# A change to a kernel

A Trainium2 kernel in raw Bass. Each change is traced through the code before it is run; then its result is given, and at the end why.

## The inputs

From the reference program:

~~~python
kernel_name = 'mk_gnn_resnorm_d4_gnn_r32_8e0280'
~~~

The reference program's inputs, by name, type and shape:

~~~text
x: float32 [3125, 256]
src: int32 [53125]
dst: int32 [53125]
edge_attr_128: float32 [53125, 128]
edge_type_16: int32 [53125]
L0_gnn_W1: float32 [256, 128]
L0_gnn_a1: float32 [1, 256]
L0_gnn_W2: float32 [256, 128]
L0_gnn_a2: float32 [1, 256]
L1_gnn_relvectors: float32 [16, 256]
L1_gnn_w_ih: float32 [768, 256]
L1_gnn_w_hh: float32 [768, 256]
L1_gnn_b_ih: float32 [768]
L1_gnn_b_hh: float32 [768]
L2_gnn_W: float32 [256, 256]
L2_gnn_b: float32 [256]
L2_gnn_mag_w: float32 [1, 256]
L2_gnn_mag_b: float32 [1]
L2_gnn_attn_w: float32 [1, 512]
L3_gnn_Wq1: float32 [256, 256]
L3_gnn_bq1: float32 [256]
L3_gnn_Wk1: float32 [256, 256]
L3_gnn_bk1: float32 [256]
L3_gnn_Wv1: float32 [256, 256]
L3_gnn_bv1: float32 [256]
L3_gnn_We1: float32 [128, 256]
L3_gnn_be1: float32 [256]
L3_gnn_Ws1: float32 [256, 256]
L3_gnn_bs1: float32 [256]
L3_gnn_Wq2: float32 [256, 256]
L3_gnn_bq2: float32 [256]
L3_gnn_Wk2: float32 [256, 256]
L3_gnn_bk2: float32 [256]
L3_gnn_Wv2: float32 [256, 256]
L3_gnn_bv2: float32 [256]
L3_gnn_We2: float32 [128, 256]
L3_gnn_be2: float32 [256]
L3_gnn_Ws2: float32 [256, 256]
L3_gnn_bs2: float32 [256]
~~~

## The kernel

This version passes the check below. Parts that the changes do not touch are left out, as marked.

~~~python
from contextlib import ExitStack
import concourse.bass as bass
from concourse import mybir
F32 = mybir.dt.float32
I32 = mybir.dt.int32
BF16 = mybir.dt.bfloat16
ALU = mybir.AluOpType
ACT = mybir.ActivationFunctionType
AX = mybir.AxisListType.X
P = 128
N, F = 3125, 256
E = 53125
# ... lines 13 to 22 left out
ET = 440
# ... lines 24 to 26 left out
HB = 8
NH = ET // HB
# ... lines 29 to 31 left out
LHW = 260
KVW = 256 + LHW
BIG = 1.0e30
H3, C3 = 4, 64
# ... lines 36 to 44 left out
def graph_layers(nc, a, out):
    ctx = ExitStack()
    with ctx:
# ... lines 48 to 90 left out
        pen = sb("pen", [H3 * NB, NBT, P], BF16)
        contn = sb("contn", [H3 * NB, NBT, P], BF16)
# ... lines 93 to 110 left out
        def bc_last(ap, n):
            return ap.unsqueeze(2).broadcast_to([P, GRP, n])
# ... lines 113 to 138 left out
        def start_up():
# ... lines 140 to 145 left out
            with ExitStack() as scope:
# ... lines 147 to 173 left out
                with nc.Block() as block:
# ... lines 175 to 219 left out
                    def _(dve):
# ... lines 221 to 228 left out
                        step(nc.vector.tensor_tensor(pick[:, :, :], few.unsqueeze(1).broadcast_to([P, NT - 1, NT - 1]),
                                                     few.unsqueeze(2).broadcast_to([P, NT - 1, NT - 1]), ALU.is_equal))
# ... lines 231 to 261 left out
                        step(nc.vector.tensor_tensor(less_t[:, :, :], bc[:, 0:NT].unsqueeze(1).broadcast_to([TP, J, NT]),
                                                     tv[:, :].unsqueeze(2).broadcast_to([TP, J, NT]), ALU.is_le))
                        step(nc.vector.tensor_reduce(per_t[:, 0, :], less_t[:, :, :], AX, ALU.add))
                        step(nc.vector.tensor_tensor(less_t[:, :, :], less_t[:, :, :], bc[:, NT:2 * NT].unsqueeze(1).broadcast_to([TP, J, NT]), ALU.mult))
# ... lines 266 to 271 left out
                        for n in range(2):
                            for lr in range(2):
                                step(nc.vector.tensor_tensor(wprod[:, :, :], w0[:, :, n * P:(n + 1) * P], bc_a[:, 2 * n + lr, :].unsqueeze(1).broadcast_to([P, 2, P]), ALU.mult))
# ... lines 275 to 288 left out
                        step(nc.vector.scalar_tensor_tensor(by_tile, per_t[:, 0, :].unsqueeze(2).broadcast_to([TP, J, P]), -float(P), by_tile, ALU.mult, ALU.add))
# ... lines 290 to 339 left out
                    def _(act):
                        act.dma_start(w0[:, :, 0:P], a["L0_gnn_W1"].rearrange("(k p) f -> p k f", p=P)).then_inc(ld_w, 16)
                        act.dma_start(w0[:, :, P:F], a["L0_gnn_W2"].rearrange("(k p) f -> p k f", p=P)).then_inc(ld_w, 16)
                        for n, name in enumerate(("L0_gnn_a1", "L0_gnn_a2")):
                            act.dma_start(bc_a[:, 2 * n:2 * n + 2, :].rearrange("p a c -> p (a c)"), a[name].broadcast_to([P, F])).then_inc(ld_w, 16)
# ... lines 345 to 388 left out
        def aggregate0():
# ... lines 390 to 394 left out
            R, per = H3 * NB, NBT * P // 2
# ... lines 396 to 402 left out
            with ExitStack() as scope:
# ... lines 404 to 408 left out
                with nc.Block() as block:
# ... lines 410 to 417 left out
                    def _(sp):
                        def segments(part):
                            if part == 0:
# ... lines 421 to 423 left out
                                for h in range(H3):
                                    sp.dma_start(dB[h * NB:(h + 1) * NB, :, :], lo_tab[:].rearrange("(b i e) -> i b e", i=NB, e=P)).then_inc(d_in, 16)
                            elif part == 1:
# ... lines 427 to 429 left out
                            elif part == 2:
                                sp.wait_ge(c_out, 32)
                                for h in range(H3):
# ... lines 433 to 435 left out
                            elif part == 3:
# ... lines 437 to 439 left out
                            elif part == 4:
# ... lines 441 to 443 left out
                        for g in range(NH):
                            if g >= 4:
                                sp.wait_ge(oht_ready, g - 3)
                            sp.dma_start(lo_b[:, g % 4, :], lo_tab[g * HB * P:(g + 1) * HB * P].unsqueeze(0).broadcast_to([P, HB * P])).then_inc(lo_in[g % 4], 16)
# ... lines 448 to 451 left out
                    def _(dve):
                        step = Chain(dve, dv)
                        def one_hots(g):
# ... lines 455 to 460 left out
                            nc.vector.tensor_tensor(oh[:, g % 2, :, :], iota_n[:, :].unsqueeze(1).broadcast_to([P, HB, P]),
                                                    dlocT[:, g * HB:(g + 1) * HB].unsqueeze(2).broadcast_to([P, HB, P]), ALU.is_equal).then_inc(oh_ready, 1)
# ... lines 463 to 481 left out
                        def segments(part):
                            if part == 0:
# ... lines 484 to 490 left out
                            elif part == 1:
                                dve.wait_ge(d_in, 16 * H3)
                                step(nc.vector.tensor_tensor(cB[:, :, 1:P], dB[:, :, 1:P], dB[:, :, 0:P - 1], ALU.is_equal))
                            elif part == 2:
                                dve.wait_ge(c_in, 16 * 2 * H3)
# ... lines 496 to 498 left out
                            elif part == 3:
                                nc.vector.tensor_reduce(all_c[:, 0, :], cB[:, :, :], AX, ALU.min)
                            elif part == 4:
# ... lines 502 to 504 left out
                            elif part == 5:
# ... lines 506 to 509 left out
                        for g in range(NH):
                            if g + 1 < NH:
                                logits(g + 1)
                            add_windows(g)
                            if g + 2 < NH:
                                one_hots(g + 2)
                            at = {10: 0, 12: 1, 22: 2, 23: 3, 24: 4, 30: 5}.get(g)
# ... lines 517 to 519 left out
                    def _(act):
                        for g in range(NH):
# ... lines 522 to 525 left out
                            for u in range(HB):
                                for h in range(2):
                                    part = grow[:, s0 + u, h * P:(h + 1) * P]
                                    last = nc.scalar.activation(part, part, ACT.Copy, scale=grow[:, s0 + u, F + h:F + h + 1])
                                last.then_inc(rows_ready, 1)
                    @block.tensor
                    def _(pe):
# ... lines 533 to 542 left out
                        for g in range(NH):
                            if g + 1 < NH:
# ... lines 545 to 553 left out
        def finish0():
# ... lines 555 to 557 left out
            with ExitStack() as scope:
# ... lines 559 to 565 left out
                with nc.Block() as block:
# ... lines 567 to 572 left out
                    def _(dve):
                        step = Chain(dve, dv)
                        def shares(i):
# ... lines 576 to 580 left out
                            step(nc.vector.tensor_tensor(r.rearrange("p n (h c) -> p n h c", h=2), group(acc, i)[:, :, 0:F].rearrange("p n (h c) -> p n h c", h=2),
                                                         rden.unsqueeze(3).broadcast_to([P, GRP, 2, P]), ALU.mult))
# ... lines 583 to 640 left out
                    def _(sp):
# ... lines 642 to 645 left out
                        for n in range(2):
                            sp.dma_start(bc_a2[:, n, :], a["L2_gnn_attn_w"][:, n * F:(n + 1) * F].broadcast_to([P, F])).then_inc(ld_x, 16)
                        sp.dma_start(bc_b2[:, 0:F], a["L2_gnn_b"].unsqueeze(0).broadcast_to([P, F])).then_inc(ld_x, 16)
                        sp.dma_start(bc_b2[:, F:F + 1], a["L2_gnn_mag_b"].unsqueeze(0).broadcast_to([P, 1])).then_inc(ld_x, 16)
# ... lines 650 to 652 left out
                        sp.dma_start(bc_t[:, :], a["L1_gnn_b_ih"].unsqueeze(0).broadcast_to([P, 768])).then_inc(ld_x, 16)
                        sp.dma_start(bc_b[:, :], a["L1_gnn_b_hh"].unsqueeze(0).broadcast_to([P, 768])).then_inc(ld_x, 16)
# ... lines 655 to 665 left out
        def aggregate1():
# ... lines 667 to 674 left out
            with ExitStack() as scope:
# ... lines 676 to 683 left out
                with nc.Block() as block:
# ... lines 685 to 692 left out
                    def _(sp):
                        for g in range(NH + 1):
                            if g < NH:
# ... lines 696 to 709 left out
                        sp.wait_ge(at_taken, 2 * NH + 1)
                        for u in range(2):
                            sp.wait_ge(aT_out[u], (NH + 1 - u) // 2 * 16)
# ... lines 713 to 717 left out
                    def _(dve):
                        def one_hots(g):
# ... lines 720 to 722 left out
                            nc.vector.tensor_tensor(oh[:, g % 2, :, :], iota_n[:, :].unsqueeze(1).broadcast_to([P, HB, P]),
                                                    dlocT[:, g * HB:(g + 1) * HB].unsqueeze(2).broadcast_to([P, HB, P]), ALU.is_equal)
                            nc.vector.tensor_tensor(grow[:, s0:s0 + HB, F:AC], iota_r[:, :].unsqueeze(1).broadcast_to([P, HB, NREL]),
                                                    typT[:, g * HB:(g + 1) * HB].unsqueeze(2).broadcast_to([P, HB, NREL]), ALU.is_equal).then_inc(oh_ready, 1)
# ... lines 727 to 735 left out
                        def score_weights(n):
                            step(nc.vector.tensor_tensor(wprod[:, :, :], w2T[:, :, 0:F], bc_a2[:, n, :].unsqueeze(1).broadcast_to([P, 2, F]), ALU.mult))
# ... lines 738 to 749 left out
                        for g in range(NH):
                            if g + 1 < NH:
# ... lines 752 to 758 left out
                    def _(act):
# ... lines 760 to 766 left out
                        for g in range(NH):
                            if g + 1 < NH:
# ... lines 769 to 773 left out
                            if g + 1 < NH:
                                take_transposed(g + 1, 1)
                        act.wait_ge(at_ready, 2 * NH + 1)
                        act.wait_ge(aT_out[0], (NH + 1) // 2 * 16)
                        nc.scalar.copy(aT[:, 0, 0:P], PS[6][:, 0:P]).then_inc(at_taken, 1)
                    @block.tensor
                    def _(pe):
# ... lines 781 to 803 left out
                        for g in range(NH):
                            pe.wait_ge(oh_ready, g + 1)
                            for u in range(HB):
# ... lines 807 to 811 left out
                                if u % 4 == 3 and g + 1 < NH:
# ... lines 813 to 818 left out
                                if g == NH - 1 and u == 3:
                                    pe.wait_ge(fix_in, 16)
                                    pe.wait_ge(at_taken, 2 * NH)
                                    nc.tensor.transpose(PS[6][:, 0:P], afix[:, :], ident[:, :]).then_inc(at_ready, 1)
            gathers_done(ET, RA)
        def finish1():
# ... lines 825 to 831 left out
            with ExitStack() as scope:
# ... lines 833 to 836 left out
                u_rows = held(scope, "u_f1", [P, GRP, F])
                acc_zero = sem("f1_acc_zero")
                with nc.Block() as block:
# ... lines 840 to 919 left out
                    def _(dve):
# ... lines 921 to 930 left out
                        for i in range(NG):
                            g, nn, u = gates[:, i % 2, :, :], rows[:, i % 2, :, :], u_rows[:, :, :]
# ... lines 933 to 1035 left out
        PAIRS = ET // 2
        LAG = 12
        STEPS = PAIRS + LAG + 1
# ... lines 1039 to 1041 left out
        def softmax_at(p):
            b, k = (p // 8 - 1, p % 8) if p < PAIRS else (NBT - 1, p - PAIRS)
            return (b, k) if b >= 0 and k < 4 else None
        class RunningSoftmax:
# ... lines 1046 to 1070 left out
            def pe(self, pe, b, part, scores_ready, count):
                R, one = self.R, ident[0:1, 0:1]
                if part == 0:
# ... lines 1074 to 1078 left out
                elif part == 1:
                    pe.wait_ge(self.run_ready, b + 1)
                    nc.tensor.transpose(self.ends, self.run[:, P - 1:P], ident[0:R, 0:R]).then_inc(self.ends_in, 1)
                elif part == 2:
                    pe.wait_ge(self.car_ready, b + 1)
                    nc.tensor.transpose(self.car, self.rowC[:, 0, :], one).then_inc(self.car_in, 1)
                elif part == 3:
                    pe.wait_ge(self.tot_ready, b + 1)
                    nc.tensor.transpose(self.firsts, self.tot[:, 0:1], ident[0:R, 0:R]).then_inc(self.firsts_in, 1)
                elif part == 4:
                    pe.wait_ge(self.back_ready, b + 1)
                    nc.tensor.transpose(self.back, self.rowC[:, 1, :], one).then_inc(self.back_in, 1)
                elif part == 6:
# ... lines 1092 to 1096 left out
            def act(self, act, b, part):
                if part == 4:
# ... lines 1099 to 1102 left out
            def dve(self, dve, step, b, part):
# ... lines 1104 to 1107 left out
                if part == 0:
                    dve.wait_ge(self.x_in, b + 1)
                    nc.vector.tensor_tensor_scan(self.run[:, :], keep, self.x, -BIG, ALU.add, ALU.max).then_inc(self.run_ready, 1)
                elif part == 1:
# ... lines 1112 to 1118 left out
                elif part == 2:
# ... lines 1120 to 1126 left out
                elif part == 3:
# ... lines 1128 to 1140 left out
                elif part == 4:
# ... lines 1142 to 1145 left out
                elif part == 5:
# ... lines 1147 to 1150 left out
        def aggregate2():
# ... lines 1152 to 1155 left out
            with ExitStack() as scope:
# ... lines 1157 to 1161 left out
                sm = RunningSoftmax(scope, "s2", 1, -1.0e9)
                def weighed(c):
                    return tiles_of(c) if c >= 0 else 0
                with nc.Block() as block:
# ... lines 1166 to 1173 left out
                    def _(sp):
                        for g in range(NH):
                            if g >= 4:
                                sp.wait_ge(oht_ready, g - 3)
                            sp.dma_start(lo_b[:, g % 4, :], lo_tab[g * HB * P:(g + 1) * HB * P].unsqueeze(0).broadcast_to([P, HB * P])).then_inc(lo_in[g % 4], 16)
                    @block.vector
                    def _(dve):
# ... lines 1181 to 1186 left out
                        def one_hots(g):
                            if g >= 2:
                                dve.wait_ge(products, (g - 1) * HB)
                            nc.vector.tensor_tensor(oh[:, g % 2, :, :], iota_n[:, :].unsqueeze(1).broadcast_to([P, HB, P]),
                                                    dlocT[:, g * HB:(g + 1) * HB].unsqueeze(2).broadcast_to([P, HB, P]), ALU.is_equal).then_inc(oh_ready, 1)
                        def scores(g):
                            s0, b, i = g * HB % R2, g * HB // NB, g * HB % NB
                            al = sm.al[:, b % 2, 0, i:i + HB]
# ... lines 1195 to 1199 left out
                        def take_weights(b):
                            dve.wait_ge(sm.w_in, b + 1)
                            if b >= 2:
                                dve.wait_ge(rows_ready, (b - 1) * NB)
                            if b >= 1:
                                dve.wait_ge(sm.rescaled, b)
                            nc.vector.tensor_copy(sm.fm[:, :], sm.fm_in)
                            nc.vector.tensor_copy(w[:, b % 2, :], sm.w).then_inc(sm.w_taken, 1)
                        def rescale(c, block_of_first):
                            dve.wait_ge(sm.w_taken, c + 1)
                            if c > 0:
                                dve.wait_ge(added, c * NB)
                            part = acc[:, ds(block_of_first, 1), 0:F + 1].rearrange("p a c -> p (a c)")
                            nc.vector.tensor_tensor(part, part, sm.fm[:, :].broadcast_to([P, F + 1]), ALU.mult).then_inc(sm.rescaled, 1)
                            dve.wait_ge(sm.rescaled, c + 1)
# ... lines 1215 to 1220 left out
                        sm.begin().then_inc(zeroed, 1)
# ... lines 1222 to 1224 left out
                        for b in range(SLOTS):
                            c = b - 2
                            for j in range(8):
# ... lines 1228 to 1231 left out
                                if 1 <= b <= NBT:
                                    sm.dve(dve, step, b - 1, j)
# ... lines 1234 to 1236 left out
                                if j % 4 == 1 and g + 1 < NH:
                                    places(g + 1)
                                gc = 2 * c + j // 4
                                if j % 4 == 1 and 0 <= gc + 1 < NH and c >= 0:
                                    one_hots(gc + 1)
                                if j % 4 == 3 and g < NH:
# ... lines 1243 to 1247 left out
                    def _(act):
                        for b in range(SLOTS):
                            c = b - 2
                            if c >= 0:
                                act.wait_ge(sm.w_taken, c + 1)
                            for j in range(8):
# ... lines 1254 to 1257 left out
                                if 1 <= b <= NBT:
                                    sm.act(act, b - 1, j)
                    @block.tensor
                    def _(pe):
# ... lines 1262 to 1270 left out
                        for b in range(SLOTS):
                            c = b - 2
                            for j in range(8):
                                if 1 <= b <= NBT:
                                    sm.pe(pe, b - 1, j, sums_done, min(NH, 2 * b))
                                g = 2 * b + j // 4
                                if j % 4 == 2 and g < NH:
# ... lines 1278 to 1288 left out
        class Projection:
# ... lines 1290 to 1301 left out
            def load(self, sp):
                for n, letter in enumerate("qkvs"):
                    sp.dma_start(self.wq[:, :, n * F:(n + 1) * F], a[f"L3_gnn_W{letter}{self.layer}"].rearrange("(k p) f -> p k f", p=P)).then_inc(self.ld_w, 16)
                    sp.dma_start(self.b_all[:, n * F:(n + 1) * F], a[f"L3_gnn_b{letter}{self.layer}"].unsqueeze(0).broadcast_to([P, F])).then_inc(self.ld_w, 16)
                sp.dma_start(self.b_e[:, :], a[f"L3_gnn_be{self.layer}"].unsqueeze(0).broadcast_to([P, F])).then_inc(self.ld_w, 16)
# ... lines 1307 to 1342 left out
            def begin(self, dve, step):
# ... lines 1344 to 1348 left out
                step(nc.vector.memset(self.kv[:, :, :, F:KVW].rearrange("p q n (h c) -> p (q n) h c", h=H3)[:, :, :, C3:C3 + 1], 0.0))
            def take(self, dve, t):
# ... lines 1351 to 1359 left out
                by_head = lambda ap: ap.rearrange("p (h c) -> p h c", h=H3)
                nc.vector.tensor_tensor(by_head(self.kv[:, i % 2, n, F:KVW])[:, :, 0:C3], by_head(vs[:, 0:F]), by_head(b_all[:, 2 * F:3 * F]), ALU.add)
# ... lines 1362 to 1481 left out
                    @block.sync
                    def _(sp):
                        pr.load(sp)
                        for i in range(NG):
                            sp.wait_ge(x_ready, i + 1)
                            sp.dma_start(table_rows(x_tab, i), group(X, i)).then_inc(x_out, 16)
                            if i >= 1:
                                pr.store(sp, i - 1, skip_tab)
                        pr.store_tiles(sp, NG - 1, skip_tab)
                        pr.stored(sp)
                        sp.wait_ge(x_out, NG * 16)
        UB = 40
        AHEAD = 5
        DVE_HEADS = 2
        WIN3 = 3
        def attend(layer):
            tag = f"t{layer}"
            names = "lo_in0 lo_in1 lo_in2 at_in0 at_in1 at_in2 oht_ready oh_ready e_ready filled q_ready q_used sums_done msg_ready act_ready products added zeroed dve act".split()
            (lo_in0, lo_in1, lo_in2, at_in0, at_in1, at_in2, oht_ready, oh_ready, e_ready, filled, q_ready, q_used, sums_done, msg_ready, act_ready,
             products, added, zeroed, dv, ac) = [sem(f"{tag}_{n}") for n in names]
            lo_in, at_in = (lo_in0, lo_in1, lo_in2), (at_in0, at_in1, at_in2)
            with ExitStack() as scope:
                kv = held(scope, f"{tag}_kv", [P, UB, KVW])
                u_rows = kv[:, :, F:KVW].rearrange("p s (h c) -> p s h c", h=H3)
                ks = held(scope, f"{tag}_ks", [P, 2, 2, F])
                aT = held(scope, f"{tag}_aT", [ED, 3, HB * P])
                oh = held(scope, f"{tag}_oh", [P, 2, HB, P])
                ohT = held(scope, f"{tag}_ohT", [P, 2, HB * P])
                lo_b = held(scope, f"{tag}_lob", [P, 3, HB * P], BF16)
                sm = RunningSoftmax(scope, f"{tag}s", H3, None)
                with nc.Block() as block:
                    @block.gpsimd
                    def _(pool):
                        for t in range(ET):
                            if t % 2 == 0:
                                pool.wait_ge(filled, t // 2 + 1)
                            nc.gpsimd.indirect_dma_start(out=kv[:, t % UB, :], out_offset=None, in_=kv_tab,
                                                         in_offset=bass.IndirectOffsetOnAxis(ap=srcT[:, t:t + 1], axis=0),
                                                         compute_op=ALU.add).then_inc(g_ready[t % UB], 16)
                    @block.sync
                    def _(sp):
                        for g in range(NH):
                            if g >= 3:
                                sp.wait_ge(e_ready, 4 * (g - 2))
                            sp.dma_start(aT[:, g % 3, :], attrT_tab[:, g * HB * P:(g + 1) * HB * P]).then_inc(at_in[g % 3], 16)
                            if g >= 3:
                                sp.wait_ge(oht_ready, g - 2)
                            sp.dma_start(lo_b[:, g % 3, :], lo_tab[g * HB * P:(g + 1) * HB * P].unsqueeze(0).broadcast_to([P, HB * P])).then_inc(lo_in[g % 3], 16)
                    @block.vector
                    def _(dve):
                        step = Chain(dve, dv)
                        def places(g):
                            dve.wait_ge(lo_in[g % 3], (g // 3 + 1) * 16)
                            if g >= 2:
                                dve.wait_ge(q_ready, 4 * (g - 1))
                            nc.vector.tensor_scalar(ohT[:, g % 2, :], lo_b[:, g % 3, :], iota_p[:, 0:1], None, ALU.is_equal).then_inc(oht_ready, 1)
                        def times_q(p):
                            s = 2 * p % UB
                            dve.wait_ge(q_ready, p + 1)
                            for v in range(2):
                                dve.wait_ge(g_ready[s + v], gathered(2 * p + v, UB))
                            if p >= 2:
                                dve.wait_ge(sums_done, p - 1)
                            nc.vector.tensor_tensor(ks[:, p % 2, :, :], kv[:, s:s + 2, 0:F], PS[2 + p % 2][:, :].rearrange("p (v f) -> p v f", v=2), ALU.mult
                                                    ).then_inc(q_used, 1)
                        def sum_channels(p):
                            b, i = 2 * p // NB, 2 * p % NB
                            dve.wait_ge(q_used, p + 1)
                            nc.vector.tensor_reduce(sm.al[:, b % 2, :, i:i + 2].rearrange("p h v -> p v h"), ks[:, p % 2, :, :].rearrange("p v (h c) -> p v h c", h=H3),
                                                    AX, ALU.add).then_inc(sums_done, 1)
                        def take_weights(b):
                            dve.wait_ge(sm.w_in, b + 1)
                            if b >= 1:
                                dve.wait_ge(sm.rescaled, b)
                            nc.vector.tensor_copy(sm.fm[:, :], sm.fm_in)
                            for i in range(0, tiles_of(b), HB):
                                u = (b * NB + i) % UB
                                last = nc.vector.tensor_copy(u_rows[:, u:u + HB, :, C3:C3 + 1].rearrange("p v h a -> p v (h a)"),
                                                             sm.w.rearrange("p (h i) -> p i h", h=H3)[:, i:i + HB, :])
                            last.then_inc(sm.w_taken, 1)
# ... lines 1562 to 1570 stand in the diff
                                dve.wait_ge(added, c * NB)
                            part = acc[:, ds(block_of_first, 1), 0:LHW].rearrange("p a (h c) -> p (a h) c", h=H3)
                            nc.vector.tensor_tensor(part, part, sm.fm[:, :].unsqueeze(2).broadcast_to([P, H3, C3 + 1]), ALU.mult).then_inc(sm.rescaled, 1)
                            dve.wait_ge(sm.rescaled, c + 1)
                        def add_window(t, block_of):
                            dve.wait_ge(products, t + 1)
                            if t > 0:
                                dve.wait_ge(added, t)
                            window = acc[:, ds(block_of, 1), 0:LHW].rearrange("p a c -> p (a c)")
                            nc.vector.tensor_tensor(window, window, PS[4 + t % WIN3][:, 0:LHW], ALU.add).then_inc(added, 1)
                        def add_pair(t, block_of):
                            for v in range(2):
                                add_window(t + v, block_of[(t + v) % HB])
                        nc.vector.memset(u_rows[:, :, :, C3:C3 + 1], 0.0).then_inc(zeroed, 1)
                        sm.begin().then_inc(zeroed, 1)
                        dve.wait_ge(zeroed, 2)
                        places(0)
                        blocks = None
                        for p in range(STEPS):
                            q, batch = p - LAG, softmax_at(p)
                            if p < PAIRS:
                                times_q(p)
                            if batch:
                                sm.dve(dve, step, batch[0], 2 * batch[1])
                            if p < PAIRS:
                                sum_channels(p)
                            if 1 <= q:
                                add_pair(2 * q - 2, blocks)
                            if q >= 0 and q % 4 == 0 and q < PAIRS:
                                blocks = tile_ints(2, 2 * q, HB, mybir.EngineType.DVE, NT - 1)
                                if q % 8 == 0:
                                    rescale(q // 8, blocks[0])
                            if p % 4 == 1 and (p + 3) // 4 < NH:
                                places((p + 3) // 4)
                            if batch:
                                sm.dve(dve, step, batch[0], 2 * batch[1] + 1)
                                if batch[1] == 3:
                                    take_weights(batch[0])
                            if p % 4 == 3 and 0 <= (p - 11) // 4 < NH:
                                weigh_first_heads((p - 11) // 4)
                    @block.scalar
                    def _(act):
                        def fill(p):
                            u = 2 * p % UB
                            e = PS[p % 2][:, :].rearrange("p (v f) -> p v f", v=2)
                            act.wait_ge(e_ready, p + 1)
                            if 2 * p >= UB:
                                act.wait_ge(products, 2 * p + 2 - UB)
                            nc.scalar.copy(kv[:, u:u + 2, 0:F], e)
                            nc.scalar.copy(u_rows[:, u:u + 2, :, 0:C3], e.rearrange("p v (h c) -> p v h c", h=H3)).then_inc(filled, 1)
                        step = Chain(act, ac)
                        def one_hots(q):
                            if q >= NB // 2:
                                act.wait_ge(products, 2 * q + 2 - NB)
                            pair = oh[:, q // 4 % 2, 2 * q % HB:2 * q % HB + 2, :]
                            for v in range(2):
                                last = nc.scalar.activation(pair[:, v, :], iota_n[:, :], ACT.Abs, bias=dlocT[:, 2 * q + v:2 * q + v + 1], scale=-1.0)
                            step(last)
                            nc.scalar.activation(pair, pair, ACT.Relu, bias=ones[:, 0:1], scale=-1.0).then_inc(oh_ready, 1)
                        act.wait_ge(zeroed, 1)
                        for p in range(AHEAD):
                            fill(p)
                        for p in range(STEPS):
                            q, batch = p - LAG, softmax_at(p)
                            if p + AHEAD < PAIRS:
                                fill(p + AHEAD)
                            if batch and batch[1] == 2:
                                sm.act(act, batch[0], 4)
                            if 0 <= q + 1 < PAIRS:
                                one_hots(q + 1)
                            if 0 <= q < PAIRS:
                                if q % 8 == 0:
                                    act.wait_ge(sm.w_taken, q // 8 + 1)
                                for t in range(2 * q, 2 * q + 2):
                                    for h in range(DVE_HEADS, H3):
                                        part = u_rows[:, t % UB, h, 0:C3]
                                        last = nc.scalar.activation(part, part, ACT.Copy, scale=u_rows[:, t % UB, h, C3:C3 + 1])
                                    last.then_inc(act_ready, 1)
                    @block.tensor
                    def _(pe):
                        def edge_terms(p):
                            g = p // 4
                            if p % 4 == 0:
                                pe.wait_ge(at_in[g % 3], (g // 3 + 1) * 16)
                            if p >= 2:
                                pe.wait_ge(filled, p - 1)
                            for v in range(2):
                                u = (2 * p + v) % HB
                                mm = nc.tensor.matmul(PS[p % 2][:, v * F:(v + 1) * F], aT[:, g % 3, u * P:(u + 1) * P], we[:, :], start=True, stop=True)
                            mm.then_inc(e_ready, 1)
                        def queries(p, blocks):
                            g = p // 4
                            if p % 4 == 0:
                                pe.wait_ge(oht_ready, g + 1)
                            if p >= 2:
                                pe.wait_ge(q_used, p - 1)
                            for v in range(2):
                                u = (2 * p + v) % HB
                                mm = nc.tensor.matmul(PS[2 + p % 2][:, v * F:(v + 1) * F], ohT[:, g % 2, u * P:(u + 1) * P],
                                                      H[:, ds(blocks[u], 1), :].rearrange("p b f -> p (b f)"), start=True, stop=True)
                            mm.then_inc(q_ready, 1)
                        blocks = tile_ints(2, 0, HB, mybir.EngineType.PE, NT - 1)
                        for p in range(AHEAD + 1):
                            edge_terms(p)
                        queries(0, blocks)
                        def scatter(q):
                            for t in range(2 * q, 2 * q + 2):
                                if t % HB == 0:
                                    pe.wait_ge(msg_ready, t // HB + 1)
                                if t % 2 == 0:
                                    pe.wait_ge(oh_ready, q + 1)
                                pe.wait_ge(act_ready, t + 1)
                                if t >= WIN3:
                                    pe.wait_ge(added, t - WIN3 + 1)
                                nc.tensor.matmul(PS[4 + t % WIN3][:, 0:LHW], oh[:, t // HB % 2, t % HB, :],
                                                 kv[:, t % UB, F:KVW], start=True, stop=True).then_inc(products, 1)
# ... lines 1687 to 1692 stand in the diff
                            if p + 1 < PAIRS:
                                if (p + 1) % 4 == 0:
                                    blocks = tile_ints(2, 2 * (p + 1), HB, mybir.EngineType.PE, NT - 1)
                                queries(p + 1, blocks)
                            if batch:
                                sm.pe(pe, batch[0], 2 * batch[1] + 1, sums_done, 0)
                            if 0 <= q < PAIRS:
                                scatter(q)
            gathers_done(ET, UB)
        def sums_by_head(step, i, q, den, r):
            sums = group(acc, i)[:, :, 0:LHW].rearrange("p n (h c) -> p n h c", h=H3)
            step(nc.vector.tensor_scalar(den[:, q, 0, :, :], sums[:, :, :, C3], 1.0e-16, None, ALU.add))
            step(nc.vector.reciprocal(den[:, q, 1, :, :], den[:, q, 0, :, :]))
            for n in range(GRP):
                last = nc.vector.tensor_tensor(r[:, n, :].rearrange("p (h c) -> p h c", h=H3), sums[:, n, :, 0:C3],
                                               den[:, q, 1, n, :].unsqueeze(2).broadcast_to([P, H3, C3]), ALU.mult)
            step(last)
        def between():
            ld = [sem(f"b_ld{i}") for i in range(NG)]
            ld_x = [sem(f"b_ld_x{u}") for u in range(2)]
            h_ready, dv = [sem("b_" + n) for n in "h_ready dve".split()]
            with ExitStack() as scope:
                skip = held(scope, "skip_b", [P, NT, F])
                rows = held(scope, "rows_b", [P, 2, GRP, F])
                den = held(scope, "den_b", [P, 2, 2, GRP, H3])
                xr = held(scope, "xr_b", [P, 2, GRP, F])
                pr = Projection(scope, 2, H, xr)
                acc_zero = sem("b_acc_zero")
                with nc.Block() as block:
                    @block.gpsimd
                    def _(pool):
                        for i in range(NG):
                            pool.wait_ge(h_ready, i + 1)
                            nc.gpsimd.memset(group(acc, i), 0.0).then_inc(acc_zero, 1)
                    @block.sync
                    def _(sp):
                        def rows_of_x(i):
                            sp.dma_start(xr[:, i % 2, :, :], table_rows(x_tab, i)).then_inc(ld_x[i % 2], 16)
                        sp.dma_start(group(skip, 0), table_rows(skip_tab, 0)).then_inc(ld[0], 16)
                        pr.load(sp)
                        for i in range(1, NG):
                            sp.dma_start(group(skip, i), table_rows(skip_tab, i)).then_inc(ld[i], 16)
                        for i in range(2):
                            rows_of_x(i)
                        for i in range(NG):
                            if i + 1 < NG:
                                pr.store(sp, i, skip2_tab)
                            else:
                                pr.store_tiles(sp, i, skip2_tab)
                            if i + 2 < NG:
                                rows_of_x(i + 2)
                        pr.stored(sp)
                    @block.vector
                    def _(dve):
                        step = Chain(dve, dv)
                        def rest(i):
                            q, r = i % 2, rows[:, i % 2, :, :]
                            sums_by_head(step, i, q, den, r)
                            dve.wait_ge(ld[i], 16)
                            step(nc.vector.tensor_tensor(r, r, group(skip, i), ALU.add))
                            nc.vector.tensor_scalar(group(H, i), r, 0.0, None, ALU.max).then_inc(h_ready, 1)
                        def add_bias(i):
                            dve.wait_ge(ld_x[i % 2], (i // 2 + 1) * 16)
                            step(nc.vector.tensor_tensor(xr[:, i % 2, :, :], xr[:, i % 2, :, :], pr.b_all[:, 3 * F:4 * F].unsqueeze(1).broadcast_to([P, GRP, F]), ALU.add))
                        rest(0)
                        pr.begin(dve, step)
                        for i in range(NG):
                            add_bias(i)
                            for n in range(GRP):
                                pr.take(dve, i * GRP + n)
                                if n == 1 and i + 1 < NG:
                                    rest(i + 1)
                    @block.scalar
                    def _(act):
                        for t in range(NT):
                            pr.take_turned(act, t)
                    @block.tensor
                    def _(pe):
                        def turn(t):
                            if t % GRP == 0:
# ... lines 1773 to 1780 left out
        def last_rows():
            ld = [sem(f"l_ld{i}") for i in range(NG)]
            var_ready, std_ready, f_ready, y_ready, y_out, dv = [sem("l_" + n) for n in "var_ready std_ready f_ready y_ready y_out dve".split()]
            with ExitStack() as scope:
                skip = held(scope, "skip_l", [P, NT, F])
                rows = held(scope, "rows_l", [P, 3, GRP, F])
                den = held(scope, "den_l", [P, 2, 2, GRP, H3])
# ... lines 1788 to 1854 left out
~~~

## The check

Each version is built for the chip and then run in the instruction-level simulator with its race detector on. The run must end, and the outputs must be finite and agree with the reference within bounds. A version can fail by a data race, a semaphore race, a deadlock, NaN or inf, wrong values, a read of memory that it has not written, or a refusal by the build. The simulator fills memory that was never written with NaN and refuses most reads of bytes that still belong to an earlier tile. The race detector takes semaphore waits and drains, with what follows from them, as order. Queue order serves between TensorE's matmuls and transposes, except in the row-tile case below; on another engine it does not order a compute instruction's write after an earlier compute instruction's read, whatever the distance. It also counts as data races, when nothing orders them, two engines on one PSUM bank and 32-partition quadrant, reads included; two matmuls from different row tiles of one tiling mode into one bank and quadrant; and two Pool instructions in which different Q7 cores both read or both write the same 16 partitions, the cores being counted from each operand's start partition. A wait on an engine's compute instruction covers its earlier compute instructions. Most reads of SBUF or PSUM bytes last written under another tensor's name are refused, padding included.

## Change 1, to the kernel above

~~~diff
--- before.py
+++ after.py
@@ -1562,9 +1562,9 @@
                         def weigh_first_heads(g):
                             dve.wait_ge(sm.w_taken, g // 2 + 1)
                             u = g * HB % UB
-                            part = u_rows[:, u:u + HB, 0:DVE_HEADS, 0:C3]
-                            nc.vector.tensor_tensor(part, part, u_rows[:, u:u + HB, 0:DVE_HEADS, C3:C3 + 1].broadcast_to([P, HB, DVE_HEADS, C3]),
-                                                    ALU.mult).then_inc(msg_ready, 1)
+                            part, i = u_rows[:, u:u + HB, 0:DVE_HEADS, 0:C3], g % 2 * HB
+                            weights = sm.w.rearrange("p (h i) -> p i h", h=H3)[:, i:i + HB, 0:DVE_HEADS].unsqueeze(3)
+                            nc.vector.tensor_tensor(part, part, weights.broadcast_to([P, HB, DVE_HEADS, C3]), ALU.mult).then_inc(msg_ready, 1)
                         def rescale(c, block_of_first):
                             dve.wait_ge(sm.w_taken, c + 1)
                             if c > 0:
@@ -1687,6 +1687,8 @@
                         for p in range(STEPS):
                             q, batch = p - LAG, softmax_at(p)
                             if batch:
+                                if batch[1] == 0 and batch[0] > 0:
+                                    pe.wait_ge(msg_ready, 2 * batch[0])
                                 sm.pe(pe, batch[0], 2 * batch[1], sums_done, min(PAIRS, 8 * batch[0] + 8))
                             if p + AHEAD + 1 < PAIRS:
                                 edge_terms(p + AHEAD + 1)
~~~

### Trace

1. The diff, in order.
 - Hunk 1, `weigh_first_heads(g)` on the Vector queue: the multiplier moves from `u_rows[..., C3:C3 + 1]` to `sm.w`, indexed by `i = g % 2 * HB`. The output `part` and the increment of `msg_ready` stay.
 - Hunk 2, the TensorE loop: before part 0 of every batch but the first, `pe.wait_ge(msg_ready, 2 * batch[0])` is added.

2. Constants. `PAIRS = ET // 2` = 220, `LAG` = 12, STEPS = 233, NH = 55. One batch spans 8 pairs (`rescale(q // 8, ...)`, `b = 2 * p // NB`), so NB = 16. The pairs 0 to 219 make batches 0 to 27, so NBT = 28, and the last batch holds 8 tiles (432 to 439).

3. Shape of the new operand. `sm.w.rearrange("p (h i) -> p i h", h=H3)` is the view `take_weights` already uses. `[:, i:i + HB, 0:DVE_HEADS].unsqueeze(3)` gives [P, 8, 2, 1], broadcast to [P, 8, 2, 64], which matches `part`. Group g holds tiles 8g to 8g+7 of batch g // 2, so `g % 2 * HB` picks the right half. Where `sm.w` lives is declared in lines left out. If it is PSUM, the Trainium skill's PSUM page permits one PSUM tensor input to a Vector instruction, and the other input here is SBUF `u_rows`, so the operand stands.

4. Which batch does `sm.w` hold when it is read? Early trip: `take_weights(0)` runs at p = 11 (batch (0, 3), since 11 // 8 - 1 = 0 and 11 % 8 = 3). `weigh_first_heads(0)` follows in the same trip, (11 - 11) // 4 = 0. Group 1 comes at p = 15. Batch 1 begins at p = 16. Both groups read batch 0's weights. Middle trip, b = 13: `take_weights(13)` at p = 115, group 26 at p = 115, group 27 at p = 119, batch 14 from p = 120. Same alignment.

5. Does the new wait order TensorE's next writes after these reads? For batch 1 at p = 16 it asks for `msg_ready` >= 2, reached by groups 0 and 1 (p = 11 and 15). For batch 14 at p = 120 it asks for 28, reached by group 27 at p = 119. In general batch b at p = 8b + 8 needs group 2b - 1, issued by Vector at p = 8b + 7. Vector's trip 8b + 7 needs `q_ready` for that pair, produced one TensorE trip earlier, and products of earlier `scatter` calls, so nothing there waits on TensorE's trip 8b + 8. The regular batches run on.

6. The last batch. `softmax_at(p)` returns `(p // 8 - 1, p % 8) if p < PAIRS else (NBT - 1, p - PAIRS)`. For p = 216 to 219 it gives batch 26, k = 0 to 3. For p = 220 to 223 it gives batch 27, k = 0 to 3. Batch 27 starts at p = 220, four trips after batch 26 began instead of eight. TensorE at p = 220 therefore waits for `msg_ready` >= 54, that is, group 53. When does Vector issue group 53? `p % 4 == 3` with (p - 11) // 4 = 53 gives p = 223. At p = 219 only group 52 has been issued, so the count can reach 53.

7. Can Vector reach p = 223 while TensorE stands at p = 220? At p = 220 Vector meets `sm.dve(dve, step, 27, 0)`, whose printed line is `dve.wait_ge(self.x_in, b + 1)`, so 28. The line that raises `x_in` is left out; TensorE's part 0 is its evident source. Even setting that aside, Vector must pass parts 1 to 7 of batch 27 and `take_weights(27)`, with `dve.wait_ge(sm.w_in, 28)`, before group 53 in trip 223. TensorE's later parts of batch 27 (`ends_in`, `car_in`, `firsts_in`, `back_in` transposes) all sit behind its blocked wait on the same queue. No other engine increments `msg_ready`; its only `.then_inc(msg_ready, 1)` is in `weigh_first_heads`.

8. A second point on the same tail: group 53 belongs to batch 26, yet in program order it stands after `take_weights(27)` at p = 223, when `sm.w` would hold batch 27's weights. The old form read per-row copies in `u_rows`, which outlived the change of batch. That would give wrong values, but only if the queue got that far.

9. Weighing. Batches 0 to 26 pass with order intact. At p = 220 TensorE needs an increment that Vector can issue only after work TensorE has yet to do for batch 27. The cycle holds on every schedule and comes before the stale-batch read of step 8. The forecast is a deadlock at the last batch of `attend`.

Verdict before the run: it deadlocks (chance of passing: 2 in 100).

### Result

The version deadlocked.

~~~text
DeadlockException: Deadlock detected!
simulate(): machine quiescent with 18 timeline(s) still parked — deadlock:
  core 0 I-55468: parked on SemWait { wait: SyncWait { sync_type: semaphore, id: 160, ant_name: Some("t1s_x_in"), wait_mode: sem_ge_imm, wait_value: Some(28), wait_reg: None }, receive_overhead_ns: 7 }
  core 0 I-58692: parked on SemWait { wait: SyncWait { sync_type: semaphore, id: 167, ant_name: Some("t1s_back_ready"), wait_mode: sem_ge_imm, wait_value: Some(28), wait_reg: None }, receive_overhead_ns: 8 }
[cut]
~~~

## Trying a fix

Steps 6 to 8 found this fault. `t1s_x_in` parked at 28 is likely Vector entering batch 27; `t1s_back_ready` at 28 is batch 27's carry chain. Group 53 must be issued at p = 219, before that chain, with group 54 following `take_weights(27)` at p = 223.

~~~diff
--- before.py
+++ after.py
@@ -1607,6 +1607,8 @@
                                 if batch[1] == 3:
                                     take_weights(batch[0])
-                            if p % 4 == 3 and 0 <= (p - 11) // 4 < NH:
-                                weigh_first_heads((p - 11) // 4)
+                            first = (p - 11) // 4
+                            if p % 4 == 3 and 0 <= first < NH - 1:
+                                for g in {NH - 3: (NH - 3, NH - 2), NH - 2: (NH - 1,)}.get(first, (first,)):
+                                    weigh_first_heads(g)
                     @block.scalar
                     def _(act):
~~~

At p = 219 Vector has waited for all gathers and taken batch 26's weights, so groups 52 and 53 both read the right `sm.w`, and `msg_ready` reaches 54 before x_in 28 is asked for. Group 54 reads batch 27's first half at p = 223. The total stays 55. The remaining risk is a PSUM bank race with softmax work in left-out lines, or a layout fault the deadlock hid; both seem small. Chance of passing: 88 in 100.

The patched version passed the check.

The run confirms that the wait for 54 can be met and that groups 53 and 54 give right values four trips earlier. The patch cures the fault and keeps both hunks; it gives up only the even spacing of the last groups. It was not run on a chip. "Group 53 must be issued at p = 219" is too strong: the head of trip 220, before `sm.dve`, would also precede the chain. Vector's wait for `x_in` at 28, on entering batch 27, is printed; what raises `x_in` stands in left-out lines, and the printed part of the message does not show TensorE's wait on `msg_ready` for 54, which follows from the code.

## Why change 1 failed

The rule comes from the code's counts: a wait must be reachable by increments that do not depend on what stands behind it. Before the change TensorE had no such wait here, and the weights were per-row copies in `u_rows`, which the next batch did not replace for these tiles. A chip would hang too; the Trainium skill's page on debugging hangs names unsatisfiable semaphore waits as a cause.

The trace in hindsight. Steps 6 and 7 decided it, and they hold. Step 7's "TensorE's part 0 is its evident source" rested on left-out lines, and the message does not name the incrementer. Step 3 left open whether `sm.w` is in PSUM; the result does not say, though the patched version keeps the operand and passes. Step 8's second fault, group 53 reading `sm.w` after `take_weights(27)`, was never reached. The patched version lacks it: group 53 now follows `take_weights(26)` at p = 219, and group 54 follows `take_weights(27)` at p = 223.

To carry over. When a change adds a wait on a count of work from a pipelined loop, recount it at the last, irregular trips: check that the increments it counts do not depend, through any queue, on work that stands behind the wait.
